# Start-up schedule of a two-layer graph attention kernel: adjacency conversion, value-split loops, early packing, second-phase loads and gather-buffer clearing

A Trainium2 kernel in raw Bass, reviewed for correctness before it was run.

## The reference

~~~python
import numpy as np
import jax
import jax.numpy as jnp
def _softmax(x, axis=-1):
    return jax.nn.softmax(x, axis=axis)
def _gelu(x):
    return jax.nn.gelu(x, approximate=True)
def _silu(x):
    return jax.nn.silu(x)
def _sigmoid(x):
    return jax.nn.sigmoid(x)
def _layernorm(x, axis=-1, eps=1e-5):
    m = jnp.mean(x, axis=axis, keepdims=True)
    v = jnp.var(x, axis=axis, keepdims=True)
    return (x - m) / jnp.sqrt(v + eps)
def _scatter_add(tgt, idx, src, axis=0):
    return tgt.at[idx].add(src)
def _segment_sum(src, seg, n):
    return jax.ops.segment_sum(src, seg, n)
kernel_name = 'mk_adj_preln_d2_adj_256_02dfce'
def setup_inputs(seed: int = 0):
    np.random.seed(seed)
    _w = jnp.asarray
    def _rec_inputs():
        import jax
        import jax.numpy as jnp
        _gk = jax.random.key(seed)
        x = -0.000929 + 1 * jax.random.normal(jax.random.fold_in(_gk, 1), (8192, 256), jnp.float32)
        _a = jax.random.bernoulli(jax.random.fold_in(_gk, 2), 0.000488281, (8192, 8192))
        _a = jnp.logical_or(_a, jnp.swapaxes(_a, -1, -2))
        _a = jnp.logical_or(_a, jnp.eye(8192, dtype=bool))
        adj = _a.astype(jnp.int32)
        return x, adj
    x, adj = _rec_inputs()
    def _L0_gnn_setup():
        import jax, jax.numpy as jnp
        import numpy as np
        NEG_INF = -1000000000.0
        LEAKY_SLOPE = 0.2
        key = jax.random.key(seed)
        k1, k2, k3, k4 = jax.random.split(key, 4)
        N, F_IN, F_OUT = (4096, 256, 256)
        h = jax.random.normal(k1, (N, F_IN), dtype=jnp.float32)
        adj = jax.random.randint(k2, (N, N), 0, 2, dtype=jnp.int32)
        W = jax.random.normal(k3, (F_IN, F_OUT), dtype=jnp.float32) / np.sqrt(F_IN)
        a = jax.random.normal(k4, (2 * F_OUT,), dtype=jnp.float32) / np.sqrt(2 * F_OUT)
        return {'h': h, 'adj': adj, 'W': W, 'a': a}
    _L0_gnn_all = _L0_gnn_setup()
    _L0_gnn_in = {k: v for k, v in _L0_gnn_all.items() if k in ('W', 'a', )}
    del _L0_gnn_all
    def _L1_gnn_setup():
        import jax, jax.numpy as jnp
        import numpy as np
        N, D = (8192, 256)
        NEG_BIG = -9000000000000000.0
        key = jax.random.key(seed)
        k1, k2, k3 = jax.random.split(key, 3)
        h = jax.random.normal(k1, (N, D), dtype=jnp.float32)
        adj = jax.random.randint(k2, (N, N), 0, 2, dtype=jnp.int32)
        bound = np.sqrt(6.0 / (2 * D + 1)).astype(np.float32)
        a = jax.random.uniform(k3, (2 * D, 1), dtype=jnp.float32, minval=-bound, maxval=bound)
        return {'h': h, 'adj': adj, 'a': a}
    _L1_gnn_all = _L1_gnn_setup()
    _L1_gnn_in = {k: v for k, v in _L1_gnn_all.items() if k in ('a', )}
    del _L1_gnn_all
    return {
        "x": x,
        "adj": adj,
        "L0_gnn_W": _L0_gnn_in["W"],
        "L0_gnn_a": _L0_gnn_in["a"],
        "L1_gnn_a": _L1_gnn_in["a"],
    }
def reference(x, adj, L0_gnn_W, L0_gnn_a, L1_gnn_a):
    import jax
    import jax.numpy as jnp
    def _L0_gnn_ref(h, adj, W, a):
        import jax, jax.numpy as jnp
        import numpy as np
        NEG_INF = -1000000000.0
        LEAKY_SLOPE = 0.2
        Wh = h @ W
        F_OUT = Wh.shape[1]
        e_left = Wh @ a[:F_OUT]
        e_right = Wh @ a[F_OUT:]
        e = e_left[:, None] + e_right[None, :]
        e = jnp.where(adj == 0, jnp.float32(NEG_INF), e)
        attention = jax.nn.softmax(e, axis=1)
        h_prime = attention @ Wh
        return jax.nn.leaky_relu(h_prime, negative_slope=LEAKY_SLOPE)
    def _L1_gnn_ref(h, adj, a):
        import jax, jax.numpy as jnp
        import numpy as np
        N, D = (8192, 256)
        NEG_BIG = -9000000000000000.0
        d = h.shape[1]
        h1 = h @ a[:d]
        h2 = h @ a[d:]
        e = jax.nn.leaky_relu(h1 + h2.T, negative_slope=0.01)
        attention = jnp.where(adj > 0, e, NEG_BIG)
        attention = jax.nn.softmax(attention, axis=1)
        return attention @ h
    h = jnp.maximum(_layernorm(x, axis=-1), 0.0)
    x = x + _L0_gnn_ref(h, adj, L0_gnn_W, L0_gnn_a)
    h = jnp.maximum(_layernorm(x, axis=-1), 0.0)
    x = x + _L1_gnn_ref(h, adj, L1_gnn_a)
    return x
_drawn_inputs = setup_inputs
def setup_inputs(seed=0):
    import zlib
    import numpy as np
    out = dict(_drawn_inputs(seed))
    spreads = {}
    factors = {}
    for name, (base, spread) in spreads.items():
        noise = np.random.default_rng([zlib.crc32(name.encode()), seed]).standard_normal(out[name].shape)
        drawn = base * np.exp(spread * noise) if base else spread * noise
        out[name] = jnp.asarray(drawn.astype(out[name].dtype))
    for name, factor in factors.items():
        out[name] = (out[name] * factor).astype(out[name].dtype)
    return out
~~~

## The kernel before

This version passed the check below.

Parts that the change does not touch are left out, as marked.

~~~python
import concourse.bass as bass
from concourse import mybir
from contextlib import ExitStack
def two_layer_graph_attention(nc, x, adj, w0, a0, a1, pack_w, key_w, key_pos, ident, out):
    f32, f16 = mybir.dt.float32, mybir.dt.float16
    bf16, u16, i32 = mybir.dt.bfloat16, mybir.dt.uint16, mybir.dt.int32
    ALU = mybir.AluOpType
    ACT = mybir.ActivationFunctionType
    AX = mybir.AxisListType
    RMAX = bass.bass_isa.ReduceOp.max
    P = 128
    N, D = x.shape
    T = N // P
    EPS = 1e-5
    SLOPE0 = 0.2
    SLOPE1 = 0.01
    VS = 2048.0
    BITS = 16
    WPB = P // BITS
    ROW = D + 2
    DV = D + 1
    Q = 4
    QC = N // Q
    QB = QC // P
    XC = 8
    XB = 4
    LAG = 6
    UN = 8
    NPK = 4
    PKL = 3
    NX = 4
    SP0 = T // 2
    NS = T - SP0
    assert NS == SP0 and NS % UN == 0
    KW = 8
    KPB = P // KW
    NK = N // KW
    SLOTS = 24
    ROUNDS = 3
    pk_d = nc.dram_tensor("packed_adj", (T, P, T * WPB), u16).ap()
    x1_d = nc.dram_tensor("x_after_layer0", (T, P, D), f32).ap()
    h_d = nc.dram_tensor("h_of_layer1", (T, P, ROW), f32).ap()
    h1_d = nc.dram_tensor("h1_row", (T, P), f32).ap()
    x_v = x.rearrange("(t p) d -> p t d", p=P)
# ... lines 45 to 47 left out
    with outer:
        def psum(name):
            return outer.enter_context(nc.psum_tensor(name, [P, 512], f32))
        bank = [psum(f"bank{i}") for i in range(8)]
        h1all = outer.enter_context(nc.sbuf_tensor("h1all", [P, T], f32))
        h2all = outer.enter_context(nc.sbuf_tensor("h2all", [P, T], f32))
        cand = outer.enter_context(nc.sbuf_tensor("cand", [P, NS + 1, SLOTS], f32))
        cnt = outer.enter_context(nc.sbuf_tensor("cnt", [P, NS], f32))
        full = outer.enter_context(nc.sbuf_tensor("full", [P, 4], f32))
        idf = outer.enter_context(nc.sbuf_tensor("idf", [P, P], f32))
        ctx = ExitStack()
        with ctx:
            def sb(name, shape, dt):
                return ctx.enter_context(nc.sbuf_tensor(name, shape, dt))
            def sem(name):
                return ctx.enter_context(nc.semaphore(name))
            SH = 4
            HV = sb("HV", [P, T + SH, ROW], f32)
            H = HV[:, SH:T + SH, :]
# ... lines 67 to 182 left out
            SPARSE, DENSE = SP0, -NS
# ... lines 184 to 186 left out
            def _(sp):
# ... lines 188 to 197 left out
                for c in range(T // XC):
                    if c >= XB:
                        sp.wait_ge(x_in[c % XB], c // XB * 16)
                    sp.dma_start(H[:, c * XC:(c + 1) * XC, 0:D],
                                 x_v[:, c * XC:(c + 1) * XC, :]).then_inc(x_in[c % XB], 16)
                def load(t, off, first):
                    for q in range(Q):
# ... lines 205 to 252 left out
                for b in range(NX):
                    sp.wait_ge(x1_out[b], 16 * (T // NX))
                    sp.wait_ge(hh_out[b], 16 * (T // NX))
            @block.gpsimd
            def _(pool):
                nc.gpsimd.memset(hh[:, :, D:ROW], 1.0).then_inc(ones_set, 1)
                nc.gpsimd.memset(HV[:, SH:T + SH, D:ROW], 1.0).then_inc(ones_set, 1)
                nc.gpsimd.memset(eps[:, :], EPS).then_inc(ones_set, 1)
                pool.wait_ge(rmax_ready, 1)
                nc.gpsimd.partition_all_reduce(Mb[:, :], rmax[:, :], P, RMAX).then_inc(M_ready, 1)
                with pool.Fori(0, NS) as m:
                    pool.wait_ge(ksg_ready, m * 4 + 4)
                    nc.gpsimd.tensor_tensor(ksg[:, :], ksg[:, :], keypos[:, :], ALU.mult)\
                        .then_inc(kmul_ready, 1)
                    pool.wait_ge(kmul_ready, m + 1)
                    nc.gpsimd.tensor_tensor(kraw, kraw, ksg[:, :], ALU.add).then_inc(keys_ready, 1)
            @block.scalar
            def _(act):
                def convert(t, b, qs, first):
                    for q in qs:
                        act.wait_ge(adj_in[q], (t + 1) * 16)
                        if not first and q == qs[0]:
                            act.wait_ge(pack_done, t - 1)
                        nc.scalar.activation(adj_f[:, b, q * QC:(q + 1) * QC], adj_i[:, q, :],
                                             ACT.Copy).then_inc(conv_done, 1)
                def roots(c):
                    act.wait_ge(mv_ready, XC * (c + 1))
                    nc.scalar.activation(std[:, c * XC:(c + 1) * XC], mv[:, c * XC:(c + 1) * XC, 1],
                                         ACT.Sqrt, bias=eps[:, :]).then_inc(std_ready, 1)
                def relus(c):
                    act.wait_ge(nmr_ready, c + 1)
                    with act.Fori(c * XC, c * XC + XC) as t:
                        nc.scalar.activation(H[:, t, 0:D], H[:, t, 0:D], ACT.Relu,
                                             scale=rstd[:, bass.ds(t, 1)],
                                             bias=nmr[:, bass.ds(t, 1)]).then_inc(h_ready, 1)
                act.wait_ge(ones_set, 3)
                roots(0)
                for c in range(1, T // XC):
                    roots(c)
                    relus(c - 1)
                relus(T // XC - 1)
                convert(0, 0, range(Q), True)
                convert(1, 1, range(Q), True)
                act.wait_ge(nM_ready, 1)
                nc.scalar.activation(p0[:, :], r0[:, :], ACT.Exp, bias=nM[:, :]).then_inc(p0_ready, 1)
                act.wait_ge(p0s_ready, 1)
                def weigh(t, first):
                    if not first:
                        act.wait_ge(v0_ready, t - SH + 1)
                    nc.scalar.activation(V0[:, t, 0, :], H[:, t, :], ACT.Copy,
                                         scale=p0s[:, bass.ds(t, 1)]).then_inc(vhi_ready, 1)
                for t in range(SH):
                    weigh(t, True)
                with act.Fori(1, T // SH) as k:
                    for j in range(SH):
                        weigh(k * SH + j, False)
                def finish(t, b):
                    act.wait_ge(y_ready, t + 1)
                    nc.scalar.activation(ysb[:, :], yps[:, 0:D], ACT.Copy).then_inc(ysb_ready, 1)
                    act.wait_ge(mv1_ready, t + 1)
                    nc.scalar.activation(std1[:, :], mv1[:, 1:2], ACT.Sqrt, bias=eps[:, :])\
                        .then_inc(std1_ready, 1)
                    act.wait_ge(nmr1_ready, t + 1)
                    nc.scalar.activation(hh[:, b, 0:D], x1[:, b, :], ACT.Relu, scale=rstd1[:, :],
                                         bias=nmr1[:, :]).then_inc(hh_ready, 1)
                def copy_aggT(t):
                    act.wait_ge(tr_ready, t + 1)
                    nc.scalar.activation(aggT[:, :, :].rearrange("p c n -> p (c n)"), tps[:, 0:D],
                                         ACT.Copy).then_inc(aggT_ready, 1)
                def copy_keys(t, first=False):
                    act.wait_ge(keys_ps, t + 1)
                    if not first:
                        act.wait_ge(keys_used, t)
                    for i in range(2):
                        half = slice(i * NK // 2, (i + 1) * NK // 2)
                        nc.scalar.activation(kraw[:, half], kps[i][:, :], ACT.Copy,
                                             scale=1.0 / (1 << KW)).then_inc(ksg_ready, 1)
                        nc.scalar.activation(ksg[:, half], kps[i][:, :], ACT.Sign).then_inc(ksg_ready, 1)
                def step(t, j, reuse, t_has_tail=True, lists=False):
                    convert(t + 2, j % 2, range(0, Q // 2), False)
                    if t_has_tail:
                        copy_aggT(t - 1)
                    convert(t + 2, j % 2, range(Q // 2, Q), False)
                    if lists:
                        copy_keys(t)
                    if t_has_tail:
                        if reuse is not None:
                            act.wait_ge(hh_out[(j - 1) % NX], reuse)
                        finish(t - 1, (j - 1) % NX)
                step(0, 0, None, t_has_tail=False)
                act.wait_ge(v0_ready, T)
                copy_keys(0, True)
# ... lines 345 to 365 left out
            def _(dve):
# ... lines 367 to 378 left out
                def dots(c):
                    for t in range(c * XC, c * XC + XC):
                        dve.wait_ge(h_ready, t + 1)
                        if t >= 2:
                            dve.wait_ge(r_ready, t - 1)
# ... lines 384 to 387 left out
                def statistics(c):
                    dve.wait_ge(x_in[c % XB], 16 * (c // XB + 1))
                    for j in range(XC):
                        if c and j == 0:
                            dve.wait_ge(mv_ready, c * XC)
                        nc.vector.bn_stats(st[:, j, :], H[:, c * XC + j, 0:D]).then_inc(st_ready, 1)
                    for j in range(XC):
                        dve.wait_ge(st_ready, c * XC + j + 1)
                        nc.vector.bn_aggr(mv[:, c * XC + j, :], st[:, j, :]).then_inc(mv_ready, 1)
                def scales(c):
                    cs = slice(c * XC, (c + 1) * XC)
                    dve.wait_ge(std_ready, c + 1)
                    nc.vector.reciprocal(rstd[:, cs], std[:, cs]).then_inc(rstd_ready, 1)
                    dve.wait_ge(mv_ready, (c + 1) * XC)
                    dve.wait_ge(rstd_ready, c + 1)
                    nc.vector.scalar_tensor_tensor(nmr[:, cs], mv[:, cs, 0], -1.0, rstd[:, cs],
                                                   ALU.mult, ALU.mult).then_inc(nmr_ready, 1)
                for c in range(T // XC + 2):
                    if c < T // XC:
                        statistics(c)
                    if 1 <= c <= T // XC:
                        scales(c - 1)
                    if c >= 2:
                        dots(c - 2)
                dve.wait_ge(r_ready, T)
                nc.vector.reduce_max(rmax[:, :], r0[:, :], AX.X).then_inc(rmax_ready, 1)
                def take_packed(t, b, pb, reuse):
                    dve.wait_ge(pack_done, t + 1)
                    if reuse is not None:
                        dve.wait_ge(pk_out[pb], reuse)
                    nc.vector.tensor_copy(pk[:, pb, :], pkps[b][:, :]).then_inc(pk_ready, 1)
                    dve.wait_ge(pk_ready, t + 1)
                    words = pk[:, pb, :].rearrange("p (t w) -> p t w", w=WPB)
                    for k in range(BITS):
                        dst = adjT[:, b, :, k * WPB:(k + 1) * WPB]
                        if k <= 14:
                            i = nc.vector.tensor_scalar(dst, words, 1 << k, 14 - k, ALU.bitwise_and,
                                                        ALU.logical_shift_left)
                        else:
                            i = nc.vector.tensor_scalar(dst, words, 1 << k, k - 14, ALU.bitwise_and,
                                                        ALU.logical_shift_right)
                    i.then_inc(adjT_ready, 1)
                take_packed(0, 0, 0, None)
                nc.vector.memset(full[:, :], 0.0)
                nc.vector.memset(fl[:, :], 0.0)
                dve.wait_ge(M_ready, 1)
                nc.vector.tensor_scalar(nM[:, :], Mb[:, :], -1.0, None, ALU.mult).then_inc(nM_ready, 1)
                dve.wait_ge(p0_ready, 1)
                nc.vector.tensor_scalar(p0s[:, :], p0[:, :], VS, None, ALU.mult).then_inc(p0s_ready, 1)
                with dve.Fori(0, T // 4) as k:
                    for j in range(4):
                        t = k * 4 + j
                        dve.wait_ge(vhi_ready, t + 1)
                        nc.vector.scalar_tensor_tensor(V0[:, t, 1, :], H[:, t, :],
                                                       p0s[:, bass.ds(t, 1)], V0[:, t, 0, :],
                                                       ALU.mult, ALU.subtract).then_inc(v0_ready, 1)
                def normalise(t, b):
                    dve.wait_ge(acc_ready, t + 1)
                    nc.vector.reciprocal(rden[:, :], acc[b][:, D:DV]).then_inc(rden_ready, 1)
                    dve.wait_ge(rden_ready, t + 1)
                    nc.vector.tensor_scalar(agg[:, :], acc[b][:, 0:D], rden[:, :], None, ALU.mult)\
                        .then_inc(agg_ready, 1)
                def keep_dots(t, off, b):
                    nc.vector.tensor_copy(h1all[:, bass.ds(t + off, 1)], h12[:, 0:1]).then_inc(h12_kept, 1)
                    nc.vector.tensor_copy(h2all[:, bass.ds(t + off, 1)], h12[:, 1:2]).then_inc(h12_kept, 1)
                    nc.vector.tensor_copy(hh[:, b, DV:ROW], h12[:, 1:2]).then_inc(h12_kept, 1)
                def finish(t, b, n_in, reuse, kept, off):
                    dve.wait_ge(ysb_ready, t + 1)
                    nc.vector.scalar_tensor_tensor(lr[:, :], ysb[:, :], SLOPE0, ysb[:, :], ALU.mult,
                                                   ALU.max).then_inc(lr_ready, 1)
                    dve.wait_ge(lr_ready, t + 1)
                    dve.wait_ge(xt_in[b], n_in)
                    if reuse is not None:
                        dve.wait_ge(x1_out[b], reuse)
                    nc.vector.tensor_tensor(x1[:, b, :], lr[:, :], xt[:, b, :], ALU.add)\
                        .then_inc(x1_ready, 1)
# ... lines 464 to 485 left out
                def extract(t, j):
                    dve.wait_ge(keys_ready, t + 1)
                    nc.vector.memset(fence[:, 0:1], 0.0)
                    for i in range(SLOTS // 8):
                        top = k24[:, j, 8 * i:8 * i + 8]
                        nc.vector.max(top, kraw).then_inc(top_ready, 1)
                        if i < SLOTS // 8 - 1:
                            dve.wait_ge(top_ready, t * 5 + 2 * i + 1)
# ... lines 494 to 499 left out
                BITS_OPS = 6 + 5 * ROUNDS - 1 + 2
                PER = BITS_OPS + 4
# ... lines 502 to 529 left out
                def decode_list(e, j):
                    nc.vector.memset(fence[:, 1:2], 0.0)
                    words = kc[:, j, :, :]
                    for i in range(SLOTS // 8):
                        top = c24[:, j, 8 * i:8 * i + 8]
                        nc.vector.max(top, words).then_inc(c24_ready, 1)
                        if i < SLOTS // 8 - 1:
                            dve.wait_ge(c24_ready, (e * UN + j) * 5 + 2 * i + 1)
# ... lines 538 to 541 left out
                def decode_end(e):
# ... lines 543 to 546 left out
                    nc.vector.reduce_max(fl[:, 2:3], c24[:, :, SLOTS - 1:SLOTS], AX.XY)\
                        .then_inc(dec_ready, 1)
                    nc.vector.tensor_copy(cand[:, bass.ds(e * UN, UN), :], c24[:, :, :])
                    dve.wait_ge(dec_ready, at + 1)
                    nc.vector.reduce_sum(cnt8[:, :], khi[:, :, :], AX.X).then_inc(dec_ready, 1)
                    dve.wait_ge(dec_ready, at + 3)
                    nc.vector.tensor_copy(cnt[:, bass.ds(e * UN, UN)], cnt8[:, :])
                    nc.vector.tensor_tensor(full[:, :], full[:, :], fl[:, :], ALU.max)\
                        .then_inc(dec_ready, 1)
                    dve.wait_ge(dec_ready, at + 4)
                def decode(e, j):
# ... lines 558 to 560 left out
                    if j == UN - 1:
                        decode_end(e)
                def step(t, j, pk_reuse, n_in, x1_reuse, kept, off, ahead=True, lists=False, e=None):
                    if n_in is not None:
                        normalise(t - 1, (j - 1) % 2)
                    if ahead:
                        take_packed(t + 1, (j + 1) % 2, (j + 1) % NPK, pk_reuse)
                    if lists:
                        extract(t - 1, (j - 1) % UN)
                    if e is not None:
                        decode(e, j)
                    if n_in is not None:
                        finish(t - 1, (j - 1) % NX, n_in, x1_reuse, kept, off)
                def counts(t):
                    return (16 * ((t + 1) // NPK) or None, 16 * ((t - 1) // NX + 1),
                            16 * ((t - 1) // NX) or None, 3 * (t - 1) or None, offset(t - 2))
                def body(k, off, lists):
                    for j in range(UN):
                        done = (j - 1) // NX
                        step(k * UN + j, j, k * 32 + 16 * ((j + 1) // NPK),
                             k * 32 + 16 * (done + 1), k * 32 + 16 * done,
                             k * 3 * UN + 3 * (j - 1), off, lists=lists,
                             e=k - 1 if lists else None)
                step(0, 0, None, None, None, None, None)
                for t in range(1, UN):
                    step(t, t, *counts(t), lists=True)
                with dve.Fori(1, NS // UN) as k:
                    body(k, SPARSE, True)
                for j in range(UN):
                    step(NS + j, j, *counts(NS + j), lists=j == 0, e=NS // UN - 1)
                with dve.Fori(NS // UN + 1, T // UN - 1) as k:
                    body(k, DENSE, False)
                for j in range(UN):
                    t = T - UN + j
                    step(t, j, *counts(t), ahead=t + 1 < T)
                normalise(T - 1, 1)
                finish(T - 1, NX - 1, *counts(T)[1:])
                keep_dots(T - 1, DENSE, NX - 1)
            @block.tensor
            def _(pe):
# ... lines 601 to 605 left out
                last.then_inc(ups_ready, 1)
                def pack(t, b, first):
                    if not first:
                        pe.wait_ge(pk_ready, t - 1)
                    for q in range(Q):
                        pe.wait_ge(conv_done, t * Q + q + 1)
                        for jb in range(q * QB, (q + 1) * QB):
                            last = nc.tensor.matmul(pkps[b][:, jb * WPB:(jb + 1) * WPB],
                                                    adj_f[:, b, jb * P:(jb + 1) * P], packw[:, :],
                                                    start=True, stop=True)
                    last.then_inc(pack_done, 1)
                def keys(t, b):
                    pe.wait_ge(adjT_ready, t + 1)
                    if t is not 0:
                        pe.wait_ge(ksg_ready, t * 4)
                    for jb in range(T):
                        at = jb * KPB % (NK // 2)
                        last = nc.tensor.matmul(kps[jb * KPB // (NK // 2)][:, at:at + KPB],
                                                adjT_h[:, b, jb, :], keyw[:, :],
                                                start=True, stop=True)
                    last.then_inc(keys_ps, 1)
                def transpose_agg(t):
                    pe.wait_ge(agg_ready, t + 1)
                    for c in range(2):
                        last = nc.tensor.transpose(tps[:, c * P:(c + 1) * P],
                                                   agg[:, c * P:(c + 1) * P], idf[:, :])
                    last.then_inc(tr_ready, 1)
                def project(t):
                    pe.wait_ge(aggT_ready, t + 1)
                    for c in range(2):
                        last = nc.tensor.matmul(yps[:, 0:D], aggT[:, c, :], w_sb[:, c, :],
                                                start=(c == 0), stop=(c == 1))
                    last.then_inc(y_ready, 1)
                def aggregate(t, b, v0_wait=False, reuse=True, tail=True):
                    pe.wait_ge(adjT_ready, t + 1)
                    if reuse:
                        pe.wait_ge(agg_ready, t - 1)
                    for jb in range(T):
                        if v0_wait:
                            pe.wait_ge(v0_ready, jb + 1)
                        for s in range(2):
                            last = nc.tensor.matmul(acc[b][:, 0:DV], adjT_h[:, b, jb, :],
                                                    V0[:, jb, s, 0:DV], start=(jb == 0 and s == 0),
                                                    stop=(jb == T - 1 and s == 1))
                        if tail and jb == T // 4:
                            transpose_agg(t - 1)
                        if tail and jb == 3 * T // 4:
                            project(t - 1)
                    last.then_inc(acc_ready, 1)
                pack(0, 0, True)
                pe.wait_ge(ubc_ready, 1)
                keys(0, 0)
                pack(1, 1, True)
                aggregate(0, 0, v0_wait=True, reuse=False, tail=False)
                pack(2, 0, False)
                keys(1, 1)
                aggregate(1, 1, reuse=False)
                with pe.Fori(1, NS // 2) as k:
                    for b in range(2):
                        pack(k * 2 + b + 1, (b + 1) % 2, False)
                        keys(k * 2 + b, b)
                        aggregate(k * 2 + b, b)
                with pe.Fori(NS // 2, T // 2 - 1) as k:
                    for b in range(2):
                        pack(k * 2 + b + 1, (b + 1) % 2, False)
                        aggregate(k * 2 + b, b)
                pack(T - 1, 1, False)
                aggregate(T - 2, 0)
                aggregate(T - 1, 1)
                transpose_agg(T - 1)
                project(T - 1)
        G = 4
        NG = T // G
        NGD = SP0 // G
        GC = G * P
        CB = 4
        NC = T // CB
        HS = 4
        GB = 8
        NB = SLOTS // GB
        GT = NS // NGD
        BIG = 2.0 ** 100
        SURE = 12
        STEP = 3
        CT = NC // GT
        assert CT == NB + 1
        assert GT == 4
        LATE = 2
        ctx = ExitStack()
        with ctx:
            def sb(name, shape, dt):
                return ctx.enter_context(nc.sbuf_tensor(name, shape, dt))
            def sem(name):
                return ctx.enter_context(nc.semaphore(name))
# ... lines 700 to 728 left out
            E = sb("E", [P, 2, T], f32)
# ... lines 730 to 778 left out
            pdum_done = sem("pdum_done")
            gat_in = [sem(f"gat_in{i}") for i in range(NB)]
            e8_ready = sem("e8_ready")
            m8_ready = sem("m8_ready")
# ... lines 783 to 788 left out
            x1s_in = [sem(f"x1s_in{i}") for i in range(2)]
            so_out = [sem(f"so_out{i}") for i in range(2)]
            block = ctx.enter_context(nc.Block())
            @block.sync
            def _(sp):
                def load_words(g, b):
                    sp.dma_start(pkg[:, b, :, :], pk_d[bass.ds(g * G, G), :, :]
                                 .rearrange("g p n -> p g n")).then_inc(pkg_in[b], 16)
                def load_h1(g, b):
                    sp.dma_start(h1bc[:, b, :], h1_d[bass.ds(g * G, G), :]
                                 .rearrange("g p -> (g p)").rearrange("(o n) -> o n", o=1)
                                 .partition_broadcast(P)).then_inc(h1bc_in[b], 16)
                for b in range(HS):
                    sp.dma_start(hs[:, b, :], h_d[b]).then_inc(h_in[b], 16)
                load_words(0, 0)
                load_words(1, 1)
                sp.wait_ge(h1T_sb, 1)
                sp.dma_start(h1_d, h1T[:, :]).then_inc(h1_out, 16)
                sp.wait_ge(h1_out, 16)
                load_h1(0, 0)
                load_h1(1, 1)
                with sp.Fori(1, T // HS) as k:
                    for b in range(HS):
                        sp.wait_ge(v_ready, (k - 1) * (2 * HS) + 2 * b + 2)
                        sp.dma_start(hs[:, b, :], h_d[bass.ds(k * HS + b, 1), :, :]
                                     .rearrange("o p n -> p (o n)")).then_inc(h_in[b], 16)
                def group(g, b, ahead, first):
                    if not first:
                        sp.wait_ge(o_out, g * 16)
                    sp.dma_start(x1g[:, :, :], x1_d[bass.ds(g * G, G), :, :]
                                 .rearrange("g p n -> p g n")).then_inc(x1g_in, 16)
                    if ahead:
                        sp.wait_ge(bits_ready, g * NC + NC)
                        load_words(g + 2, b)
                        sp.wait_ge(sign_ready, g * NC + NC)
                        load_h1(g + 2, b)
                    sp.wait_ge(o_ready, g * G + G)
                    sp.dma_start(out_v[:, bass.ds(g * G, G), :], x1g[:, :, :]).then_inc(o_out, 16)
                group(0, 0, True, True)
                group(1, 1, True, False)
                with sp.Fori(1, NGD // 2 - 1) as k:
                    for b in range(2):
                        group(k * 2 + b, b, True, False)
# ... lines 832 to 834 left out
                for b in range(2):
                    sp.wait_ge(so_out[b], NS // 2 * 16)
                with sp.If(sp.value_load(redi[0:1, NS + 1:NS + 2]) > 0):
                    load_words(NGD, 0)
                    load_words(NGD + 1, 1)
                    load_h1(NGD, 0)
                    load_h1(NGD + 1, 1)
                    with sp.Fori(NGD // 2, NG // 2 - 1) as k:
                        for b in range(2):
                            group(k * 2 + b, b, True, False)
                    group(NG - 2, 0, False, False)
                    group(NG - 1, 1, False, False)
                    sp.wait_ge(o_out, NG * 16)
            @block.gpsimd
            def _(pool):
                nc.gpsimd.memset(gat[:, :, :, :], 0.0).then_inc(gat_zero, 1)
                nc.gpsimd.memset(pdum[:, :], 0.0).then_inc(gat_zero, 1)
                pool.wait_ge(mx_ready, 1)
                nc.gpsimd.partition_all_reduce(red[:, :], red_in[:, :], P, RMAX).then_inc(M_all, 1)
                pool.wait_ge(redi_ready, 1)
                pool.wait_ge(gat_zero, 2)
                h_rows = h_d.rearrange("t p n -> (t p) n")
                fetched = [pool.alloc_register(f"fetched{r}") for r in range(NB)]
                for r in range(NB):
                    pool.reg_mov(fetched[r], 0)
                def batch_complete(r):
                    pool.wait_ge(gat_in[r], pool.snap(fetched[r]))
                    pool.sem_inc(gathered, 1)
                def gather_tile(m, b, first):
                    count = pool.value_load(redi[0:1, bass.ds(m, 1)])
                    for i in range(NB):
                        pool.wait_ge(ix_ready, m + 1)
                        if not first:
                            pool.wait_ge(row_added, (m - 1) * SLOTS + (i + 1) * GB)
                        if not first or i:
                            pool.wait_ge(pdum_done, m * NB + i)
                        nc.gpsimd.tensor_tensor(pdum[:, 0:1], pdum[:, 1:2], pdum[:, 1:2], ALU.mult)\
                            .then_inc(pdum_done, 1)
                        def fetch(slots):
                            for s in slots:
                                pool.indirect_dma_start(
                                    gat[:, i, s - i * GB, :], None, h_rows,
                                    bass.IndirectOffsetOnAxis(ap=ix[:, b, s:s + 1], axis=0))\
                                    .then_inc(gat_in[i], 16)
                            pool.reg_add(fetched[i], fetched[i], 16 * len(slots))
                        def fetch_if(s0, s1):
                            with pool.If(count > s0):
                                fetch(range(s0, s1))
                        s = i * GB
                        end = s + GB
                        told = first and i == 0
                        while s < end:
                            if s < SURE:
                                e = min(end, SURE, s + STEP)
                                fetch(range(s, e))
                            else:
# ... lines 891 to 903 left out
            def _(act):
# ... lines 905 to 914 left out
                def high_halves(t, j, n_in):
                    act.wait_ge(h_in[j], n_in)
                    for s, V in ((0, Vp), (1, Vn)):
                        nc.scalar.activation(V[:, t, 0, :], hs[:, j, :], ACT.Copy,
                                             scale=Es[:, s, t:t + 1]).then_inc(vhi1_ready, 1)
                def signs(n, b, g2, c, reuse):
                    if reuse:
                        act.wait_ge(chunk_used, n - 1)
# ... lines 923 to 934 left out
                def scale_sums(g):
                    act.wait_ge(fac_ready, g * 2 + 2)
                    act.wait_ge(evn_ready, g * G + G)
                    for i in range(G):
                        nc.scalar.activation(evn[:, i, 0:D], evn[:, i, 0:D], ACT.Copy,
                                             scale=fac[:, 1, i:i + 1]).then_inc(on_ready, 1)
                def weights(q, i):
                    act.wait_ge(gathered, q + 1)
                    if q is not 0 and q is not 1:
                        act.wait_ge(m8_ready, q - 1)
                    for k, scale in ((0, 1.0), (1, SLOPE1)):
                        nc.scalar.activation(e8[:, i % 2, k, :], gat[:, i % NB, :, DV], ACT.Exp, scale=scale,
                                             bias=hbt[:, i // NB % 2, k:k + 1]).then_inc(e8_ready, 1)
                def tile_out(m, b, fill=True):
                    act.wait_ge(so_ready, m + 1)
# ... lines 950 to 987 left out
                with act.If(act.value_load(redi[0:1, NS + 1:NS + 2]) > 0):
                    def dense(g, g2, n_in, tail):
                        act.wait_ge(h1bc_in[g2], n_in)
                        for c in range(NC):
# ... lines 992 to 1002 left out
            def _(dve):
# ... lines 1004 to 1010 left out
                def indices(m, b):
                    nc.vector.tensor_copy(hbt[:, b, :], hb[:, :, bass.ds(m + SP0, 1)]
                                          .rearrange("p k o -> p (k o)"))
                    nc.vector.tensor_scalar(ix[:, b, :], cand[:, bass.ds(m, 1), :]
                                            .rearrange("p o s -> p (o s)"), -1.0, 0.0, ALU.add,
                                            ALU.max).then_inc(ix_ready, 1)
                nc.vector.memset(cand[:, NS:NS + 1, :], 0.0)
                nc.vector.memset(hb[:, :, T:T + 1], 0.0)
# ... lines 1019 to 1032 left out
                dve.wait_ge(s01_ready, 1)
                nc.vector.tensor_tensor(tM[:, :], sM[:, 0, :], sM[:, 1, :], ALU.max).then_inc(tM_ready, 1)
                dve.wait_ge(tM_ready, 1)
                for s in range(2):
# ... lines 1037 to 1047 left out
                def low_halves(t, j):
                    for s, V in ((0, Vp), (1, Vn)):
                        dve.wait_ge(vhi1_ready, 2 * t + s + 1)
                        nc.vector.scalar_tensor_tensor(V[:, t, 1, :], hs[:, j, :],
                                                       Es[:, s, t:t + 1], V[:, t, 0, :],
                                                       ALU.mult, ALU.subtract).then_inc(v_ready, 1)
                def split_chunk(n, b, g2, c, reuse, between=((), ())):
                    if reuse:
                        dve.wait_ge(chunk_used, n - 1)
# ... lines 1057 to 1111 left out
                def larger(q, k):
                    dve.wait_ge(e8_ready, 2 * q + 2)
                    nc.vector.tensor_tensor(m8[:, :], e8[:, k % 2, 0, :], e8[:, k % 2, 1, :],
                                            ALU.max).then_inc(m8_ready, 1)
                def mask_weights(q, k, m):
                    i = k % NB
# ... lines 1118 to 1122 left out
                def add_row(q, k, s):
                    i = k % NB
                    row, w, acc = gat[:, i, s, 0:DV], w8[:, k % 2, s:s + 1], sacc[:, s % 2, :]
                    if i or s >= 2:
                        dve.wait_ge(row_added, q * GB + s - 1)
                        nc.vector.scalar_tensor_tensor(acc, row, w, acc, ALU.mult, ALU.add)\
                            .then_inc(row_added, 1)
# ... lines 1130 to 1182 left out
                with dve.If(dve.value_load(redi[0:1, NS + 1:NS + 2]) > 0):
                    def dense(g, g2, n_in, tail):
                        dve.wait_ge(pkg_in[g2], n_in)
                        for c in range(NC):
# ... lines 1187 to 1229 left out
_INS = ['x', 'adj', 'L0_gnn_W', 'L0_gnn_a', 'L1_gnn_a']
def kernel(**inputs):
# ... lines 1232 to 1237 left out
    def add(name, a):
        arrays[name] = a
        args.append(nc.dram_tensor(name, a.shape, _mybir.dt.from_np(a.dtype), kind="ExternalInput").ap())
# ... lines 1241 to 1251 left out
    out = nc.dram_tensor("out", inputs["x"].shape, _mybir.dt.float32, kind="ExternalOutput").ap()
# ... lines 1253 to 1256 left out
~~~

## The change

The change shortens the serial parts at the start of both phases. ScalarE converts the first adjacency tile between the last layer-norm chunks. VectorE unpacks tile 1 before it waits for the softmax numerators, and TensorE packs tile 2 in the middle of tile 1's aggregation. The value-split and relu loops are unrolled further to pay for fewer back-edges. In the second phase the first `load_h1` is issued ahead of the second word load, and GpSimd clears only the gather slots that may stay unfetched, after its all-reduce.

~~~diff
--- before.py
+++ after.py
@@ -25,8 +25,9 @@
     XC = 8
     XB = 4
     LAG = 6
     UN = 8
+    VU = 16
     NPK = 4
     PKL = 3
     NX = 4
     SP0 = T // 2
@@ -280,19 +281,23 @@
                     nc.scalar.activation(std[:, c * XC:(c + 1) * XC], mv[:, c * XC:(c + 1) * XC, 1],
                                          ACT.Sqrt, bias=eps[:, :]).then_inc(std_ready, 1)
                 def relus(c):
                     act.wait_ge(nmr_ready, c + 1)
-                    with act.Fori(c * XC, c * XC + XC) as t:
-                        nc.scalar.activation(H[:, t, 0:D], H[:, t, 0:D], ACT.Relu,
-                                             scale=rstd[:, bass.ds(t, 1)],
-                                             bias=nmr[:, bass.ds(t, 1)]).then_inc(h_ready, 1)
+                    with act.Fori(c * 2, c * 2 + 2) as k:
+                        for j in range(XC // 2):
+                            t = k * (XC // 2) + j
+                            nc.scalar.activation(H[:, t, 0:D], H[:, t, 0:D], ACT.Relu,
+                                                 scale=rstd[:, bass.ds(t, 1)],
+                                                 bias=nmr[:, bass.ds(t, 1)]).then_inc(h_ready, 1)
                 act.wait_ge(ones_set, 3)
                 roots(0)
                 for c in range(1, T // XC):
                     roots(c)
                     relus(c - 1)
+                    if c >= T // XC - Q + 1:
+                        convert(0, 0, [c - (T // XC - Q + 1)], True)
                 relus(T // XC - 1)
-                convert(0, 0, range(Q), True)
+                convert(0, 0, [Q - 1], True)
                 convert(1, 1, range(Q), True)
                 act.wait_ge(nM_ready, 1)
                 nc.scalar.activation(p0[:, :], r0[:, :], ACT.Exp, bias=nM[:, :]).then_inc(p0_ready, 1)
                 act.wait_ge(p0s_ready, 1)
@@ -302,11 +307,13 @@
                     nc.scalar.activation(V0[:, t, 0, :], H[:, t, :], ACT.Copy,
                                          scale=p0s[:, bass.ds(t, 1)]).then_inc(vhi_ready, 1)
                 for t in range(SH):
                     weigh(t, True)
-                with act.Fori(1, T // SH) as k:
-                    for j in range(SH):
-                        weigh(k * SH + j, False)
+                for t in range(SH, VU):
+                    weigh(t, False)
+                with act.Fori(1, T // VU) as k:
+                    for j in range(VU):
+                        weigh(k * VU + j, False)
                 def finish(t, b):
                     act.wait_ge(y_ready, t + 1)
                     nc.scalar.activation(ysb[:, :], yps[:, 0:D], ACT.Copy).then_inc(ysb_ready, 1)
                     act.wait_ge(mv1_ready, t + 1)
@@ -431,13 +438,14 @@
                 nc.vector.memset(full[:, :], 0.0)
                 nc.vector.memset(fl[:, :], 0.0)
                 dve.wait_ge(M_ready, 1)
                 nc.vector.tensor_scalar(nM[:, :], Mb[:, :], -1.0, None, ALU.mult).then_inc(nM_ready, 1)
+                take_packed(1, 1, 1, None)
                 dve.wait_ge(p0_ready, 1)
                 nc.vector.tensor_scalar(p0s[:, :], p0[:, :], VS, None, ALU.mult).then_inc(p0s_ready, 1)
-                with dve.Fori(0, T // 4) as k:
-                    for j in range(4):
-                        t = k * 4 + j
+                with dve.Fori(0, T // VU) as k:
+                    for j in range(VU):
+                        t = k * VU + j
                         dve.wait_ge(vhi_ready, t + 1)
                         nc.vector.scalar_tensor_tensor(V0[:, t, 1, :], H[:, t, :],
                                                        p0s[:, bass.ds(t, 1)], V0[:, t, 0, :],
                                                        ALU.mult, ALU.subtract).then_inc(v0_ready, 1)
@@ -580,9 +588,8 @@
                         step(k * UN + j, j, k * 32 + 16 * ((j + 1) // NPK),
                              k * 32 + 16 * (done + 1), k * 32 + 16 * done,
                              k * 3 * UN + 3 * (j - 1), off, lists=lists,
                              e=k - 1 if lists else None)
-                step(0, 0, None, None, None, None, None)
                 for t in range(1, UN):
                     step(t, t, *counts(t), lists=True)
                 with dve.Fori(1, NS // UN) as k:
                     body(k, SPARSE, True)
@@ -635,9 +642,9 @@
                     for c in range(2):
                         last = nc.tensor.matmul(yps[:, 0:D], aggT[:, c, :], w_sb[:, c, :],
                                                 start=(c == 0), stop=(c == 1))
                     last.then_inc(y_ready, 1)
-                def aggregate(t, b, v0_wait=False, reuse=True, tail=True):
+                def aggregate(t, b, v0_wait=False, reuse=True, tail=True, half_way=None):
                     pe.wait_ge(adjT_ready, t + 1)
                     if reuse:
                         pe.wait_ge(agg_ready, t - 1)
                     for jb in range(T):
@@ -646,8 +653,10 @@
                         for s in range(2):
                             last = nc.tensor.matmul(acc[b][:, 0:DV], adjT_h[:, b, jb, :],
                                                     V0[:, jb, s, 0:DV], start=(jb == 0 and s == 0),
                                                     stop=(jb == T - 1 and s == 1))
+                        if half_way and jb == T // 2:
+                            half_way()
                         if tail and jb == T // 4:
                             transpose_agg(t - 1)
                         if tail and jb == 3 * T // 4:
                             project(t - 1)
@@ -656,11 +665,10 @@
                 pe.wait_ge(ubc_ready, 1)
                 keys(0, 0)
                 pack(1, 1, True)
                 aggregate(0, 0, v0_wait=True, reuse=False, tail=False)
-                pack(2, 0, False)
                 keys(1, 1)
-                aggregate(1, 1, reuse=False)
+                aggregate(1, 1, reuse=False, half_way=lambda: pack(2, 0, False))
                 with pe.Fori(1, NS // 2) as k:
                     for b in range(2):
                         pack(k * 2 + b + 1, (b + 1) % 2, False)
                         keys(k * 2 + b, b)
@@ -800,13 +808,13 @@
                                  .partition_broadcast(P)).then_inc(h1bc_in[b], 16)
                 for b in range(HS):
                     sp.dma_start(hs[:, b, :], h_d[b]).then_inc(h_in[b], 16)
                 load_words(0, 0)
-                load_words(1, 1)
                 sp.wait_ge(h1T_sb, 1)
                 sp.dma_start(h1_d, h1T[:, :]).then_inc(h1_out, 16)
                 sp.wait_ge(h1_out, 16)
                 load_h1(0, 0)
+                load_words(1, 1)
                 load_h1(1, 1)
                 with sp.Fori(1, T // HS) as k:
                     for b in range(HS):
                         sp.wait_ge(v_ready, (k - 1) * (2 * HS) + 2 * b + 2)
@@ -846,14 +854,15 @@
                     group(NG - 1, 1, False, False)
                     sp.wait_ge(o_out, NG * 16)
             @block.gpsimd
             def _(pool):
-                nc.gpsimd.memset(gat[:, :, :, :], 0.0).then_inc(gat_zero, 1)
-                nc.gpsimd.memset(pdum[:, :], 0.0).then_inc(gat_zero, 1)
                 pool.wait_ge(mx_ready, 1)
                 nc.gpsimd.partition_all_reduce(red[:, :], red_in[:, :], P, RMAX).then_inc(M_all, 1)
+                for i in range(SURE // GB, NB):
+                    nc.gpsimd.memset(gat[:, i, max(SURE - i * GB, 0):GB, :], 0.0).then_inc(gat_zero, 1)
+                nc.gpsimd.memset(pdum[:, :], 0.0).then_inc(gat_zero, 1)
                 pool.wait_ge(redi_ready, 1)
-                pool.wait_ge(gat_zero, 2)
+                pool.wait_ge(gat_zero, NB - SURE // GB + 1)
                 h_rows = h_d.rearrange("t p n -> (t p) n")
                 fetched = [pool.alloc_register(f"fetched{r}") for r in range(NB)]
                 for r in range(NB):
                     pool.reg_mov(fetched[r], 0)
~~~

## The check

The check is the build for the chip, then a run in the instruction-level simulator with its race detector on. The run must end, and the outputs must be finite and agree with the reference within bounds. The ways it can end:

A. it passes
B. a data race: two accesses to the same memory (SBUF, PSUM or DRAM) that nothing orders, a PSUM bank conflict among them
C. a semaphore race: a wait that different increments can meet, or an increment or clear that is not ordered with a wait and can change what the wait sees
D. deadlock or hang: instructions wait on each other for ever, whether the build finds the cycle, the simulator stops, or the run times out
E. NaN or inf turns up in an output or on the way
F. wrong values: finite, but they differ from the reference by more than the check allows
G. a read of memory that was never written or still holds another tile's data, or an access out of bounds
H. the build refuses the kernel: no space, an operand or instruction that the hardware rules do not allow, or a check of the builder such as low-precision accumulation
I. the chip stops the program with an error

## The review, before the run

**PE order and PSUM.** `pack(2, 0, False)` now runs inside `aggregate(1, 1)` at jb = 32, while the `acc[1]` group is open. Its matmuls use `start=True`. By the Trainium skill's PSUM page, a first matmul clears written-bits over its whole bank, so `pkps[0]` must not share `acc[1]`'s bank.
- `pkps[b]` covers 64·8 = 512 fp32, a full bank, and each `kps[i]` covers 512 as well. Two `pkps`, two `kps`, two `acc`, `tps` and `yps` fit the eight banks exactly.
- `transpose_agg` and `project` already interleave in the same way.
- `last` inside `pack` is local, so `acc_ready` still rides on the aggregation's final matmul.

**Waits of the moved pack.** `pk_ready >= 1` means the copy out of `pkps[0]` is done. `conv_done >= 9..12` comes from ACT `step(0)`, which waits for `adj_in` and for `pack_done >= 1`.
- New predecessors are `keys(1,1)` (`adjT_ready >= 2`, `ksg_ready >= 4`) and `transpose_agg(0)` (`agg_ready >= 1`).
- `ksg_ready` comes from `copy_keys(0, True)`, after `v0_ready >= 64`. `agg_ready` comes from `normalise(0)`, the first act of DVE `step(1)`. Neither waits for `pack_done >= 3`.
- `project(0)` at jb = 48 needs `copy_aggT(0)`. ACT reaches it after half of `convert(3)`, which waits for `pack_done >= 2`. There is no cycle.

**`take_packed(1, 1, 1, None)` moved forward.** The removed `step(0, ...)` had `n_in=None`, `lists=False` and `e=None`, so it did exactly this one call.
- It waits for `pack_done >= 2`. PE gets there through `keys(0,0)` (`adjT_ready >= 1`, already signalled) and `convert(1,1)`, which ACT runs before its `nM_ready` wait.
- `nM_ready` is incremented before the call, so ACT can still produce `p0`.
- `adjT[:, 1]` has no earlier reader. `take_packed(2)` overwrites `adjT[:, 0]` only after `normalise(0)` saw `acc_ready >= 1`, by which time PE has also finished `keys(0,0)`.

**Interleaved conversion.** T//XC = 8 and Q = 4, so c = 5, 6, 7 convert quarters 0, 1, 2, and `[Q - 1]` follows. `conv_done` keeps its order. ACT now blocks on `adj_in[q]` before the last relus. The x loads ahead of it on SP wait only on earlier x loads. This would hang only if the omitted first `load` waited on relu or dot results. Overlap of `adj_f` with dot scratch is unlikely: the old code already converted without waiting for `r_ready`.

**Loops.**
- Relu: k = 2c, 2c+1 and t = 4k + j give 8c..8c+7, eight `h_ready` increments per chunk as before.
- `weigh`: 0..3, 4..15, then k = 1..3 times 16, which is 64 increments. The wait `v0_ready >= t - 3` still protects the row that V0 overwrites, because SH stays 4.
- DVE: 4 × 16 = 64 trips, each waiting for `vhi_ready >= t + 1`. ACT runs at most four rows ahead, and DVE waits only for the current row.

**SP in phase two.** `load_words(1, 1)` now follows `load_h1(0, 0)`. `pkg_in[1]` still reaches 16 once before its first reader, and the h1 row does not depend on group 1's words.

**Gather clearing.** With SURE = 12, GB = 8 and NB = 3, the memsets cover `gat[:, 1, 4:8]` and `gat[:, 2, 0:8]`, slots 12..23.
- Slots 0..11 are fetched unconditionally as (0–3), (3–6), (6–8), (8–11), (11–12), each a full row of `gat[:, i, s - i * GB, :]`. Empty candidates use index 0 through the `ALU.max` clamp.
- Two memsets plus `pdum` give `gat_zero` = 3, and the wait is 3 − 1 + 1 = 3.
- That wait precedes every gather and every `pdum` product. ACT's read of all eight slots waits for `gathered`, which GpSimd increments after `gat_in`. No NaN slot reaches the exponential.

**Numerics and build.** No arithmetic or dtype changed. SBUF allocations are the same. The larger unrolls use the same expression forms as existing loops.

**Least trust:** ACT's earlier wait on `adj_in`, because the SP load code is omitted. The visible x loads leave no dependency back to ACT.

Chances: A 0.89, B 0.03, C 0.01, D 0.03, E 0.005, F 0.01, G 0.01, H 0.01, I 0.005.
Forecast: A

## The result

The version passed the check.

## Which parts matter

Each of these was run through the same check:

- the change without its part at lines 809 to 855 (from `load_h1(1, 1)`) of the kernel before: deadlocked ("DeadlockException: Deadlock detected! / simulate(): machine quiescent with 5 timeline(s) still parked — deadlock: /   core 0 I-10222: parked on SemWait { wait: SyncWait { sync_type: semaphore, id: 228, ant_name: Some("so_ready"), wait_mode: sem_ge_imm, wait_value: Some(4), wait_reg: None }, receive_overhead_ns: 4 }")

## Why

**The moved word load.** The one run with a part left out concerns `load_words(1, 1)`. In the kernel before, it stands between `load_words(0, 0)` and `sp.wait_ge(h1T_sb, 1)`. The change deletes it there and inserts it before `load_h1(1, 1)`.

The left-out part covers that insertion and the GpSimd clearing. Without it, the clearing is again as in the earlier passing version. If the deletion stayed, as the line range suggests, nothing in SP's opening issues the load.

The next load into that buffer is `load_words(g + 2, b)` in `group(1, 1, True, False)`. It stands after `sp.wait_ge(bits_ready, g * NC + NC)`, which for g = 1 asks for 32. If those increments need group 1's words, SP waits for VectorE while VectorE waits on `pkg_in[1]`.

The run deadlocked with a wait for `so_ready` at 4, which fits `act.wait_ge(so_ready, m + 1)` at m = 3. The producers of `so_ready` and `bits_ready` are in omitted lines, so the middle of this chain is inferred. In the full change the load is issued once.

**The removed `step(0, ...)`.** With `n_in=None` and neither `lists` nor `e`, that call reduced to `take_packed(1, 1, 1, None)`, which now stands before the `p0_ready` wait. It waits for `pack_done` at 2, and ScalarE runs `convert(1, 1, range(Q), True)` before its `nM_ready` wait, so no cycle arises.

Deleting the step without adding the call would have hung (not run). On TensorE, `keys(1, 1)` waits for `adjT_ready` at 2 and stands before `pack(2)`. VectorE would come, after `normalise(0)`, to `take_packed(2, ...)`, which waits for `pack_done` at 3.

**Pack inside the aggregation.** In `aggregate(1, 1, ...)`, jb = 16 runs `transpose_agg(0)`, jb = 32 runs `pack(2, 0, False)`, and jb = 48 runs `project(0)`.
- `transpose_agg(0)` needs `agg_ready` at 1, which `normalise` gives before `take_packed` in VectorE's `step(1)`.
- The pack needs `pk_ready` at 1 and `conv_done` up to 12, and ScalarE's `step(0)` supplies the latter with `pack_done` at 1.
- `project(0)` needs `copy_aggT(0)`, which follows half of `convert(3)`, and that waits for `adj_in` and for `pack_done` at 2, not 3.

The pack's matmuls use `start=True`. The Trainium skill's page "PSUM — Partial Sum Buffer" says that the first matmul of a group clears the written-bits of its whole bank in the quadrants it writes, here all four. Had `pkps[0]` shared `acc[1]`'s bank, the pack, which fills all 512 columns, would itself write over the half-built sum, and with the bits cleared the next aggregation matmul would overwrite instead of add (not run). The bank assignment is omitted; correct outputs support separate banks.

**Gather clearing.** The memsets cover block 1 slots 4 to 7 and block 2 slots 0 to 7, that is, slots 12 to 23. Slots 0 to 11 satisfy `if s < SURE:` and are always fetched. Two memsets and `pdum` give three increments, and the wait asks for NB − SURE // GB + 1 = 3. A wait left at 2 would not have covered the clear of `pdum`, which is issued last and which the dummy product reads (not run).

**Loops.** Relu covers k = 2c and 2c + 1 with four rows each, hence eight increments per chunk. `weigh` gives 4 + 12 + 3·16 = 64, and VectorE's loop gives 4·16 = 64. The guard `act.wait_ge(v0_ready, t - SH + 1)` keeps SH at 4 whatever VU is. Conversion of quarters 0, 1, 2 at c = 5, 6, 7 and then `[Q - 1]` keeps `conv_done` in order.

Apart from the part named, no piece was left out in a run of its own. The full pass covers the rest together.

## On a chip

The pass says nothing of whether the new order is faster on a chip; no time is shown. The Trainium skill's page "PSUM — Partial Sum Buffer" says that two engines in one bank and quadrant at once raise an error rather than stall, so the pack, which now may run while ScalarE reads `tps` in `copy_aggT(0)`, also relies there on `pkps[0]` having a bank of its own; the assignment is not printed.

## The review in hindsight

The forecast was right. The step "`pkg_in[1]` still reaches 16 once before its first reader" names the fact on which the deadlocked run most likely turns. The equivalence "The removed `step(0, ...)` had `n_in=None`, `lists=False` and `e=None`, so it did exactly this one call" closed another place where a deletion and an insertion had to match.

One check was narrower than it looked. For early conversion the review wrote "Overlap of `adj_f` with dot scratch is unlikely: the old code already converted without waiting for `r_ready`". That covers dots only. The old conversion came after the last `nmr_ready` wait, so the statistics of all chunks were done. The new conversion at c = 5 may run beside statistics of chunks 6 and 7, and sharing with `st` or similar scratch was not considered. The pass under the race detector shows no such conflict.

The bank count "fit the eight banks exactly" shows that separate banks are possible; the assignment itself was not visible.

## What to carry to other kernels

When a load is moved, check the deletion and the insertion as a pair: count the increments that reach the first reader, and see whether the next refill of that buffer waits for that same reader. Here the run with part of the move left out deadlocked. When a group's opening matmul is placed inside another open accumulation, confirm that the two use different banks, because the PSUM page says that it clears the written-bits of the whole bank in the quadrants it writes.
